# A change to a kernel

A Trainium2 kernel in raw Bass. Each change is traced through the code before it is run; then its result is given, and at the end why.

## The inputs

From the reference program:

~~~python
kernel_name = 'mk_dlrm_tower_d1_rec_r8_75e179'
~~~

The reference program's inputs, by name, type and shape:

~~~text
dense_ctx: float32 [2048, 16]
ids: int32 [2048, 40]
tbl_0: float32 [12500, 32]
tbl_1: float32 [125000, 32]
tbl_2: float32 [1000, 32]
tbl_3: float32 [1000, 32]
tbl_4: float32 [1250, 32]
tbl_5: float32 [1250, 32]
tbl_6: float32 [125000, 32]
tbl_7: float32 [1250, 32]
tbl_8: float32 [1250, 32]
tbl_9: float32 [1250, 32]
tbl_10: float32 [1250, 32]
tbl_11: float32 [12500, 32]
tbl_12: float32 [1000, 32]
tbl_13: float32 [1250, 32]
tbl_14: float32 [125000, 32]
tbl_15: float32 [1250, 32]
tbl_16: float32 [1250, 32]
tbl_17: float32 [1000, 32]
tbl_18: float32 [1250, 32]
tbl_19: float32 [1000, 32]
tbl_20: float32 [12500, 32]
tbl_21: float32 [12500, 32]
tbl_22: float32 [125000, 32]
tbl_23: float32 [12500, 32]
tbl_24: float32 [1000, 32]
tbl_25: float32 [1250, 32]
tbl_26: float32 [1250, 32]
tbl_27: float32 [125000, 32]
tbl_28: float32 [125000, 32]
tbl_29: float32 [12500, 32]
tbl_30: float32 [125000, 32]
tbl_31: float32 [1250, 32]
tbl_32: float32 [1000, 32]
tbl_33: float32 [1000, 32]
tbl_34: float32 [1000, 32]
tbl_35: float32 [1000, 32]
tbl_36: float32 [1000, 32]
tbl_37: float32 [1000, 32]
tbl_38: float32 [1000, 32]
tbl_39: float32 [1000, 32]
W_top1: float32 [32, 512]
b_top1: float32 [512]
W_top2: float32 [512, 256]
b_top2: float32 [256]
W_top3: float32 [256, 1]
L0_rec_W: float32 [780, 32, 32]
L0_rec_dense_w: float32 [780, 16]
L0_rec_dense_b: float32 [16]
L0_rec_gamma: float32 [16]
L0_rec_beta: float32 [16]
~~~

## The kernel

This version passes the check below.

~~~python
import concourse.bass as bass
import concourse.mybir as mybir
from concourse.alu_op_type import AluOpType as ALU
from contextlib import ExitStack
F32 = mybir.dt.float32
F32R = mybir.dt.float32r
I32 = mybir.dt.int32
BF16 = mybir.dt.bfloat16
FP16 = mybir.dt.float16
ACT = mybir.ActivationFunctionType
AX = mybir.AxisListType
FIELDS, EMB, DENSE, BATCH = 40, 32, 16, 2048
LN_EPS = 1e-3
SLOTS = 4
GROUPS = FIELDS // SLOTS
CB = 256
BT = CB // 128
CHUNKS = BATCH // CB
HID1, HID2 = 512, 256
M1, M2 = HID1 // 128, HID2 // 128
TILE = SLOTS * EMB
DIAG_B = 9 * EMB
PICKS = 5
PICK_STEPS = PICKS // SLOTS
PICKED_STEPS = -(-PICKS // SLOTS)
PICK_ROWS = 1000
PICK_P = 125
PICK_V = PICK_ROWS // PICK_P
PARTS = 3
TILES = BATCH // 128
LEAD = (0, 1, 2, 3, 3, 3, 2, 1, 1, 0)
MAX_LEAD = max(LEAD)
WSTAGE = 850
STAGE = 4 * WSTAGE
def position_order():
    return list(range(FIELDS))
def batches_of_chunk():
    out = []
    for step in range(GROUPS):
        q = GROUPS - 1 - step
        if step % 2:
            out.append(("diag", q, q, step))
        partners = [n for n in range(step) if step - n > LEAD[step]] \
            + [n for n in range(step + 1, GROUPS) if n - step <= LEAD[n]]
        out += [("full", q, GROUPS - 1 - other, step) for other in partners]
    return out
BATCHES = batches_of_chunk()
NB = len(BATCHES)
W_WIDTH = {"full": SLOTS * TILE, "diag": 2 * (TILE + DIAG_B)}
W_START = [sum(W_WIDTH[b[0]] for b in BATCHES[:n]) for n in range(NB + 1)]
W_COLS = W_START[-1]
PIECES = W_COLS // STAGE
assert PIECES * STAGE == W_COLS and NB == 50
DIAG_WINDOW = {1: 0, 2: 2, 3: 5}
DIAG_SOURCE = {1: 3, 2: 1, 3: 2}
def first_batch(step):
    return min([n for n, b in enumerate(BATCHES) if b[3] == step], default=None)
def last_batch(step):
    if step % 2 == 0:
        return first_batch(step + 1)
    return max(n for n, b in enumerate(BATCHES) if b[3] == step)
T_RING = 3
U_RING = 5
HOT_RING = 4
def slots_of_chunk(ring, swapped):
    turn, out = list(range(ring)), []
    for b in range(NB):
        out.append(turn.pop(1 if b in swapped else 0))
        turn.append(out[-1])
    assert turn == list(range(ring))
    return out
T_SLOT = slots_of_chunk(T_RING, (14, 30))
U_SLOT = slots_of_chunk(U_RING, ())
def slot_age(b, slots):
    return min(age for age in range(1, NB) if slots[(b - age) % NB] == slots[b])
PREP = {1: (None, None, None, None, 0, 1), 2: (None, None, 1, None, 4, 5), 3: (2, 2, 5, None, 7, 8),
        4: (6, 6, 9, 2, 10, 11), 5: (9, 9, 12, 6, 13, 14), 6: (12, 12, 15, 12, 16, 18),
        7: (17, 17, 20, 19, 21, 23), 8: (25, 26, 29, 26, 30, 31), 9: (33, 34, 36, 34, 37, 38),
        10: (35, 35, 39, 39, 41, 42), 11: (40, 40, 43, 40, None, None),
        12: (44, 44, None, 43, None, None), 13: (None, None, None, 48, None, None)}
HI, LO, AGAIN, COLS, STACK0, STACK1 = range(6)
MLP_KINDS = [("rows", 0)] + [("turn", 0)] + [("layer1", m) for m in range(M1)] \
    + [("layer2", m) for m in range(2 * M2)] + [("layer3", 0)]
MLP_STEPS = len(MLP_KINDS)
MLP_PLACES = ((3,), (20,), (22,), (24,), (25,), (27,), (28, 29), (32, 33), (35, 36), (44, 45), (46, 47))
MLP_START = {places[0]: n for n, places in enumerate(MLP_PLACES)}
MLP_END = {places[-1]: n for n, places in enumerate(MLP_PLACES)}
MLP_NEEDS = {"turn": 0, "layer1": 1, "layer2": 1 + M1, "layer3": MLP_STEPS - 2}
HSUM_AT = 2
LN_OPS = 10
ROOT_OP = 5
LN_AT = {5 + n + (2 if n > ROOT_OP else 0): n for n in range(LN_OPS)}
ROOT_AT = 5 + ROOT_OP + 1
INDEX_SPLIT = (PICK_STEPS + GROUPS) // 2
PIECE_AT = {0: 0, 1: 1, 2: 2, 3: 3, 4: 4}
FIRST_PIECES = len(PIECE_AT) + 1
DW_EARLY = NB * SLOTS - BATCH // DENSE
DW_LATE_AT = DW_EARLY // SLOTS
assert len(MLP_PLACES) == MLP_STEPS and max(LN_AT) < 20 and BATCH % DENSE == 0
def groups_for_batches():
    out, latest = {}, -1
    for b, (kind, q, k, _) in enumerate(BATCHES):
        need = GROUPS - 1 - min(q if kind == "diag" else k, k)
        if need > latest:
            out[b] = latest = need
    return out
COLS_FOR = groups_for_batches()
def steps_at(b, what):
    return [step for step, at in sorted(PREP.items()) if at[what] == b]
def side_uses(with_mlp, with_next):
    out = []
    for b in range(NB):
        if with_mlp and b in MLP_START:
            out.append(("mlp", MLP_START[b]))
        out += [("stack", step, half) for half in (0, 1) for step in steps_at(b, STACK0 + half)
                if step < GROUPS or with_next]
        out += [("cols", step) for step in steps_at(b, COLS) if step < GROUPS or with_next]
    return out
def picked_slots(step):
    return min(max(PICKS - SLOTS * step, 0), SLOTS)
GATHERED = [(step, r) for step in range(GROUPS) for r in range(picked_slots(step), SLOTS)]
def pick_field(t):
    return position_order()[SLOTS * (GROUPS - 1 - t // SLOTS) + t % SLOTS]
def pieces_before(b):
    return min(PIECES, -(-W_START[b + 1] // STAGE) + 2)
def tower(nc, ids, pick_ids, iota, scratch, dense_ctx, tables, w_pairs, dense_w, dense_b, gamma, beta, eye, group_sum,
          w1, b1, w2, b2, w3, out):
    order = position_order()
    ctx = ExitStack()
    with ctx:
        def sb(name, shape, dt=F32):
            return ctx.enter_context(nc.sbuf_tensor(name, shape, dt))
        def sem(name):
            return ctx.enter_context(nc.semaphore(name))
        w_stack = sb("w_stack", [128, W_COLS], F32R)
        w_raw = sb("w_raw", [128, 2, WSTAGE])
        w_high = sb("w_high", [128, 2, WSTAGE])
        dw = sb("dw", [128, NB * SLOTS, DENSE])
        index = sb("index", [128, len(GATHERED) * BT], I32)
        x_rows = sb("x_rows", [128, GROUPS, BT, TILE])
        x_halves = sb("x_halves", [128, 2, BT * SLOTS, 2, 2, EMB], F32R)
        x_stack = sb("x_stack", [128, 2, SLOTS, CB], F32R)
        x_cols = sb("x_cols", [128, 2 * GROUPS, CB])
        u = sb("u", [128, U_RING, SLOTS, CB])
        ident = sb("ident", [128, 128])
        ident_r = sb("ident_r", [128, 128], F32R)
        gsum = sb("gsum", [128, DENSE])
        ones = sb("ones", [1, 128])
        db_row = sb("db_row", [1, DENSE])
        gamma_b = sb("gamma_b", [128, DENSE])
        beta_b = sb("beta_b", [128, DENSE])
        w1_sb = sb("w1_sb", [2 * DENSE, HID1])
        w2_sb = sb("w2_sb", [128, M1, HID2])
        w3_sb = sb("w3_sb", [128, M2])
        b1_sb = sb("b1_sb", [128, M1])
        b2_sb = sb("b2_sb", [128, M2])
        h_rows = sb("h_rows", [128, BT, DENSE])
        ln_sum = sb("ln_sum", [128, BT])
        ln_mean = sb("ln_mean", [128, BT])
        ln_cent = sb("ln_cent", [128, BT, DENSE])
        ln_sq = sb("ln_sq", [128, BT, DENSE])
        ln_var = sb("ln_var", [128, BT])
        ln_ve = sb("ln_ve", [128, BT])
        ln_root = sb("ln_root", [128, BT])
        ln_rstd = sb("ln_rstd", [128, BT])
        ln_z = sb("ln_z", [128, BT, DENSE])
        ln_g = sb("ln_g", [128, BT, DENSE])
        z_rows = sb("z_rows", [128, BT, 2 * DENSE])
        hid = w_raw[:, :, :].rearrange("p a n -> p (a n)")
        hid1 = hid[:, 0:M1 * CB].rearrange("p (m n) -> p m n", m=M1)
        hid2 = hid[:, M1 * CB:(M1 + M2) * CB].rearrange("p (m n) -> p m n", m=M2)
        after_w = w_high[:, :, :].rearrange("p a n -> p (a n)")
        h_sums = after_w[:, 0:CB]
        z_cols = after_w[0:2 * DENSE, CB:2 * CB]
        y_row = after_w[0:1, 2 * CB:3 * CB]
        iota_sb = sb("iota_sb", [128, PICK_V])
        pool_cols = x_cols[0:PICK_P, :, :].rearrange("p a n -> p (a n)")
        n_parts = PICKS * PICK_V * PARTS * EMB
        parts = pool_cols[:, 0:n_parts // 2].bitcast(BF16).rearrange("p (t v s e) -> p t v s e", t=PICKS, v=PICK_V, s=PARTS)
        in_u = CB * SLOTS // (PICK_V * EMB)
        u_tables = u[0:PICK_P, U_RING - 1, :, :].rearrange("p a n -> p (a n)").rearrange(
            "p (t v e) -> p t v e", t=in_u, v=PICK_V)
        more_tables = pool_cols[:, n_parts // 2:n_parts // 2 + (PICKS - in_u) * PICK_V * EMB].rearrange(
            "p (t v e) -> p t v e", t=PICKS - in_u, v=PICK_V)
        pick_table = [u_tables[:, t] if t < in_u else more_tables[:, t - in_u] for t in range(PICKS)]
        assert n_parts // 2 + (PICKS - in_u) * PICK_V * EMB <= GROUPS * CB
        part_rest = x_rows[0:PICK_P, 0, :, :].rearrange("p b n -> p (b n)").rearrange("p (v e) -> p v e", v=PICK_V)
        picked = x_cols[:, GROUPS:2 * GROUPS, :].rearrange("p a n -> p (a n)").rearrange(
            "p (t r e) -> p t r e", t=TILES, r=PICKS)
        one_hot = [u[0:PICK_P, i, :, :].rearrange("p a n -> p (a n)").bitcast(BF16) for i in range(HOT_RING)]
        dw_flat = dw[:, :, :].rearrange("p t d -> p (t d)")
        dw_flat = dw_flat[:, DW_EARLY * DENSE:]
        pick_ids_sb = dw_flat[0:PICKS, 0:BATCH].bitcast(I32)
        wide_ids = [dw_flat[:, i * BATCH // 2:(i + 1) * BATCH // 2].bitcast(FP16) for i in range(2)]
        ids_r = w_stack[0:PICKS, W_COLS - BATCH:W_COLS]
        select_r = w_stack[0:PICKS, W_COLS - BATCH - PICKS * 128:W_COLS - BATCH].rearrange("k (t m) -> k t m", t=PICKS)
        assert BATCH + PICKS * 128 <= STAGE
        t_ps = ctx.enter_context(nc.psum_tensor("t_ps", [128, T_RING, SLOTS, CB], F32))
        side_ps = ctx.enter_context(nc.psum_tensor("side_ps", [128, 512], F32))
        h_ps = ctx.enter_context(nc.psum_tensor("h_ps", [128, 512], F32))
        picks_ps = t_ps[:, 0:2, :, :].rearrange("p a r n -> p (a r n)").rearrange("p (k n) -> p k n", k=4)
        picks_ps = picks_ps[:, :, 0:4 * PARTS * EMB].rearrange("p k (t s e) -> p k t s e", t=4, s=PARTS)
        wide_ps = t_ps[:, 2, :, :].rearrange("p r n -> p (r n)")
        def start_ps(n):
            return last_ps(n)
        def last_ps(n):
            flat = t_ps[:, :, :, :].rearrange("p a r n -> p (a r n)")
            at = n % (2 * T_RING) * 512
            return flat[:, at:at + 512]
        index_hi, index_lo = sem("index_hi"), sem("index_lo")
        gathered = [sem(f"gathered{s}") for s in range(GROUPS)]
        staged = [sem(f"staged{i}") for i in range(2)]
        w_in = [sem(f"w_in{i}") for i in range(2)]
        dw_in, dw_late_in, ident_in, mlp_in = sem("dw_in"), sem("dw_late_in"), sem("ident_in"), sem("mlp_in")
        gather_turn, index_turn = sem("gather_turn"), sem("index_turn")
        pick_ids_in, tables_in, iota_in = sem("pick_ids_in"), sem("tables_in"), sem("iota_in")
        ids_ok, wide_mm, wide_ok = sem("ids_ok"), sem("wide_mm"), sem("wide_ok")
        part_h, part_hr, part_m, part_l = sem("part_h"), sem("part_hr"), sem("part_m"), sem("part_l")
        hot, hot_used, pick_high, pick_add, pick_sum = sem("hot"), sem("hot_used"), sem("pick_high"), sem("pick_add"), sem("pick_sum")
        stored = sem("stored")
        picked_in = [sem(f"picked_in{s}") for s in range(PICKED_STEPS)]
        rows_moved = sem("rows_moved")
        dense_in, y_out = sem("dense_in"), sem("y_out")
        w_hi, w_lo = sem("w_hi"), sem("w_lo")
        x_hi, x_lo, x_dup = sem("x_hi"), sem("x_lo"), sem("x_dup")
        cols_tp, stack_tp = sem("cols_tp"), sem("stack_tp")
        cols_ok, stack_ok = sem("cols_ok"), sem("stack_ok")
        t_ok, u_ok, summed = sem("t_ok"), sem("u_ok"), sem("summed")
        h_out = sem("h_out")
        memset_ok = sem("memset_ok")
        mlp_mm, mlp_act, ln_op, root = sem("mlp_mm"), sem("mlp_act"), sem("ln_op"), sem("root")
        block = ctx.enter_context(nc.Block())
        small = [(gsum[:, :], group_sum), (db_row[:, :], dense_b), (gamma_b[:, :], gamma.to_broadcast([128, DENSE])),
                 (beta_b[:, :], beta.to_broadcast([128, DENSE])), (w1_sb[:, :], w1),
                 (w2_sb[:, :, :], w2.rearrange("(k p) n -> p k n", p=128)),
                 (w3_sb[:, :], w3), (b1_sb[:, :], b1), (b2_sb[:, :], b2)]
        def batch_no(c, b):
            return c * NB + b + 1
        def group_no(c, step):
            return c * GROUPS + step + 1
        def stack_no(c, step, half):
            return 2 * (c * GROUPS + step) + half + 1
        def mlp_no(c, n):
            return c * MLP_STEPS + n + 1
        def first(c):
            return isinstance(c, int) and c == 0
        def rows_in(c, step):
            return 16 * BT * (SLOTS - picked_slots(step)) * (c + 1)
        @block.gpsimd
        def _(pool):
            def gather(c, step):
                if step == PICK_STEPS:
                    pool.wait_ge(index_hi, 16 * (c + 1))
                if step == INDEX_SPLIT:
                    pool.wait_ge(index_lo, 16 * (c + 1))
                if not isinstance(c, int):
                    pool.wait_ge(stack_tp, stack_no(c - 1, step, 1))
                    pool.sem_inc(gather_turn, 1)
                for r in range(picked_slots(step), SLOTS):
                    table = tables[order[SLOTS * (GROUPS - 1 - step) + r]]
                    for bt in range(BT):
                        n = GATHERED.index((step, r)) * BT + bt
                        pool.indirect_dma_start(
                            x_rows[:, step, bt, r * EMB:(r + 1) * EMB], None, table,
                            bass.IndirectOffsetOnAxis(ap=index[:, n:n + 1], axis=0),
                        ).then_inc(gathered[step], 16)
            for step in range(PICK_STEPS, GROUPS):
                gather(0, step)
            with pool.Fori(1, CHUNKS) as c:
                for step in range(PICK_STEPS, GROUPS):
                    gather(c, step)
        @block.sync
        def _(sp):
            half = GATHERED.index((INDEX_SPLIT, 0)) * BT
            def load_indices(c, lo):
                if not isinstance(c, int) or c > 0:
                    for step in range(INDEX_SPLIT, GROUPS) if lo else range(PICK_STEPS, INDEX_SPLIT):
                        sp.wait_ge(gathered[step], rows_in(c - 1, step))
                        if step < PICKED_STEPS:
                            sp.sem_inc(index_turn, 1)
                src = ids[bass.ds(c, 1)].rearrange("a p n -> p (a n)")
                part = slice(half, None) if lo else slice(0, half)
                sp.dma_start(index[:, part], src[:, part]).then_inc(index_lo if lo else index_hi, 16)
            def load_piece(n):
                if n >= 2:
                    sp.wait_ge(w_in[n % 2], 256 * (n // 2))
                sp.dma_start(w_raw[:, n % 2, :], w_pairs[n]).then_inc(staged[n % 2], 16)
            def copy_piece(n):
                sp.wait_ge(w_lo, n + 1)
                if n == PIECES - 1:
                    sp.wait_ge(wide_ok, 4 * PICKS)
                for quarter in range(4):
                    if quarter == 2 and 1 <= n < PIECES - 1:
                        load_piece(n + 1)
                    at = n * STAGE + quarter * WSTAGE
                    for part in range(4):
                        half_of = w_high[:, n % 2, :] if part < 2 else w_raw[:, n % 2, :]
                        sp.dma_start(w_stack[part * EMB:(part + 1) * EMB, at:at + WSTAGE].bitcast(F32),
                                     half_of[quarter * EMB:(quarter + 1) * EMB, :]).then_inc(w_in[n % 2], 16)
            def load_picked(c):
                sp.wait_ge(stack_tp, stack_no(c - 1, PICKED_STEPS - 1, 1))
                for step in range(PICKED_STEPS):
                    src = scratch[step][:, bass.ds(c, 1)].rearrange("p a b n -> p (a b) n")
                    sp.dma_start(x_rows[:, step, :, 0:picked_slots(step) * EMB], src).then_inc(picked_in[step], 16)
            def load_dense_w(tiles, done):
                for s in range(SLOTS):
                    sp.dma_start(dw[s * EMB:(s + 1) * EMB, tiles, :],
                                 dense_w[s:s + 1, tiles].to_broadcast([EMB, tiles.stop - tiles.start, DENSE]))\
                      .then_inc(done, 16)
            load_indices(0, 0)
            sp.dma_start(pick_ids_sb, pick_ids).then_inc(pick_ids_in, 16)
            sp.dma_start(ident[:, :], eye).then_inc(ident_in, 16)
            for t in range(PICKS):
                sp.dma_start(pick_table[t], tables[pick_field(t)].rearrange("(p v) e -> p v e", v=PICK_V))\
                  .then_inc(tables_in, 16)
                if t == 0:
                    sp.dma_start(iota_sb[:, :], iota).then_inc(iota_in, 16)
            load_indices(0, 1)
            load_piece(0)
            load_piece(1)
            load_dense_w(slice(0, DW_EARLY), dw_in)
            for n in range(FIRST_PIECES - 1):
                copy_piece(n)
                if n == 2:
                    load_indices(1, 0)
            sp.wait_ge(pick_sum, 2 * PICKS)
            for step in range(PICKED_STEPS):
                fields = slice(step * SLOTS, step * SLOTS + picked_slots(step))
                sp.dma_start(scratch[step].rearrange("p c b n -> p (c b) n"),
                             picked[:, :, fields, :].rearrange("p t r e -> p t (r e)")).then_inc(stored, 16)
            copy_piece(FIRST_PIECES - 1)
            sp.wait_ge(hot, PICK_V * PICKS)
            load_dense_w(slice(DW_EARLY, NB * SLOTS), dw_late_in)
            sp.wait_ge(stored, 16 * PICKED_STEPS)
            load_picked(1)
            load_indices(1, 1)
            for n in range(FIRST_PIECES, PIECES):
                copy_piece(n)
            for dst, src in small:
                sp.dma_start(dst, src).then_inc(mlp_in, 16)
            with sp.Fori(2, CHUNKS) as c:
                load_indices(c, 0)
                load_indices(c, 1)
                load_picked(c)
        @block.scalar
        def _(act):
            def split_piece(n):
                act.wait_ge(staged[n % 2], 16 * (n // 2 + 1))
                nc.scalar.activation(w_high[:, n % 2, :].bitcast(F32R), w_raw[:, n % 2, :], ACT.Copy).then_inc(w_hi, 1)
            def widen_ids(t):
                if t >= 2:
                    act.wait_ge(hot, PICK_V * (t - 1))
                for k in range(4):
                    act.wait_ge(wide_mm, 4 * t + k + 1)
                    nc.scalar.activation(wide_ids[t % 2][:, k * 512:(k + 1) * 512],
                                         wide_ps[:, (k % 2) * 512:(k % 2 + 1) * 512], ACT.Copy).then_inc(wide_ok, 1)
            def high_part(t):
                act.wait_ge(tables_in, 16 * PICKS)
                nc.scalar.activation(parts[:, t, :, 0, :], pick_table[t], ACT.Copy).then_inc(part_h, 1)
            def middle_part(t):
                act.wait_ge(part_hr, t + 1)
                nc.scalar.activation(parts[:, t, :, 1, :], part_rest, ACT.Copy).then_inc(part_m, 1)
            def high_picked(t):
                act.wait_ge(hot_used, PICK_V * (t + 1))
                own = picked[:, :, t, :].rearrange("p (k t) e -> p k t e", k=4)
                for i in range(2):
                    ks = slice(2 * i, 2 * i + 2)
                    nc.scalar.activation(own[:, ks], picks_ps[:, ks, :, 0, :], ACT.Copy).then_inc(pick_high, 1)
            def high_half(c, step):
                own = x_halves[:, step % 2]
                rows = x_rows[:, step % GROUPS, :, :].rearrange("p b (s e) -> p (b s) e", e=EMB)
                if first(c) and step < PICKED_STEPS:
                    act.wait_ge(rows_moved, step + 1)
                if step % GROUPS < PICKED_STEPS and not (first(c) and step < GROUPS):
                    act.wait_ge(picked_in[step % GROUPS], 16 * (c + step // GROUPS))
                if step % GROUPS >= PICK_STEPS:
                    act.wait_ge(gathered[step % GROUPS], rows_in(c + step // GROUPS, step % GROUPS))
                if not first(c) or step >= 2:
                    act.wait_ge(stack_tp, stack_no(c, step - 2, 1))
                nc.scalar.activation(own[:, :, :, 0, :],
                                     rows.unsqueeze(2).to_broadcast([128, BT * SLOTS, 2, EMB]),
                                     ACT.Copy).then_inc(x_hi, 1)
            def low_again(c, step):
                own = x_halves[:, step % 2]
                act.wait_ge(x_lo, group_no(c, step))
                nc.scalar.activation(own[:, :, 1, 1, :], own[:, :, 0, 1, :],
                                     ACT.Copy).then_inc(x_dup, 1)
            def cols_out(c, step, parity, ps):
                block_no = (parity if step < GROUPS else 1 - parity) * GROUPS + GROUPS - 1 - step % GROUPS
                act.wait_ge(cols_tp, group_no(c, step))
                nc.scalar.activation(x_cols[:, bass.ds(block_no, 1), :].rearrange("p a n -> p (a n)"),
                                     ps[:, 0:CB], ACT.Copy).then_inc(cols_ok, 1)
            def stack_out(c, step, half, ps):
                act.wait_ge(stack_tp, stack_no(c, step, half))
                if half == 0 and (not first(c) or step >= 2):
                    act.wait_ge(t_ok, batch_no(c, last_batch(step - 2) if step >= 2
                                               else last_batch(step - 2 + GROUPS) - NB))
                nc.scalar.activation(x_stack[:, step % 2, 2 * half:2 * half + 2, :],
                                     ps[:, :].rearrange("p (r n) -> p r n", r=2), ACT.Copy).then_inc(stack_ok, 1)
            def sums_out(c):
                act.wait_ge(summed, batch_no(c, NB - 1))
                nc.scalar.activation(h_sums[:, :], h_ps[:, 0:CB], ACT.Copy).then_inc(h_out, 1)
            def load_dense(c):
                act.dma_start(z_rows[:, :, DENSE:2 * DENSE],
                              dense_ctx[bass.ds(c, 1)].rearrange("a (b p) n -> p (a b) n", p=128))\
                   .then_inc(dense_in, 16)
            def norm_root(c):
                act.wait_ge(ln_op, c * LN_OPS + ROOT_OP + 1)
                nc.scalar.activation(ln_root[:, :], ln_ve[:, :], ACT.Sqrt).then_inc(root, 1)
            def mlp_step(c, n, ps):
                kind, m = MLP_KINDS[n]
                act.wait_ge(mlp_mm, mlp_no(c, n))
                if kind == "rows":
                    op = nc.scalar.activation(h_rows[:, :, :], ps[:, 0:BT * DENSE]
                                              .rearrange("p (b d) -> p b d", d=DENSE), ACT.Copy)
                elif kind == "turn":
                    op = nc.scalar.activation(z_cols[:, :], ps[0:2 * DENSE, 0:CB], ACT.Copy)
                elif kind == "layer1":
                    op = nc.scalar.activation(hid1[:, m, :], ps[:, 0:CB], ACT.Relu, bias=b1_sb[:, m:m + 1])
                elif kind == "layer2":
                    at = m % 2 * 128
                    op = nc.scalar.activation(hid2[:, m // 2, at:at + 128], ps[:, 0:128], ACT.Relu,
                                              bias=b2_sb[:, m // 2:m // 2 + 1])
                else:
                    op = nc.scalar.activation(y_row[:, :], ps[0:1, 0:CB], ACT.Copy)
                op.then_inc(mlp_act, 1)
                if kind == "layer3":
                    act.wait_ge(mlp_act, mlp_no(c, n))
                    act.dma_start(out[bass.ds(c, 1), :], y_row[:, :]).then_inc(y_out, 16)
            def chunk(c, parity, before, after):
                pieces = FIRST_PIECES
                for b in range(NB):
                    if before is None:
                        while pieces < pieces_before(b):
                            split_piece(pieces)
                            pieces += 1
                    elif b == HSUM_AT:
                        sums_out(before)
                        load_dense(before)
                    if before is not None and b == ROOT_AT:
                        norm_root(before)
                    if before is not None and b in MLP_END:
                        mlp_step(before, MLP_END[b], side_ps)
                    for half in (0, 1):
                        for step in steps_at(b, STACK0 + half):
                            if step < GROUPS or after is not None:
                                stack_out(c, step, half, side_ps)
                    for step in steps_at(b, HI):
                        if step < GROUPS or after is not None:
                            high_half(c, step)
                    for step in steps_at(b, COLS):
                        if step < GROUPS or after is not None:
                            cols_out(c, step, parity, side_ps)
                    for step in steps_at(b, AGAIN):
                        if step < GROUPS or after is not None:
                            low_again(c, step)
                if before is not None:
                    act.wait_ge(y_out, 16 * (before + 1))
            act.wait_ge(pick_ids_in, 16)
            nc.scalar.activation(ids_r, pick_ids_sb, ACT.Copy).then_inc(ids_ok, 1)
            act.wait_ge(ident_in, 16)
            nc.scalar.activation(select_r, ident[0:PICKS, 0:PICKS].unsqueeze(2).to_broadcast([PICKS, PICKS, 128]),
                                 ACT.Copy).then_inc(ids_ok, 1)
            nc.scalar.activation(ident_r[:, :], ident[:, :], ACT.Copy).then_inc(ids_ok, 1)
            act.wait_ge(ids_ok, 3)
            high_part(0)
            middle_part(0)
            widen_ids(0)
            for t in range(PICKS):
                if t + 1 < PICKS:
                    high_part(t + 1)
                if t >= 1:
                    high_picked(t - 1)
                if t + 1 < PICKS:
                    middle_part(t + 1)
                    widen_ids(t + 1)
                if t in PIECE_AT:
                    split_piece(PIECE_AT[t])
            high_picked(PICKS - 1)
            act.wait_ge(pick_sum, 2 * PICKS)
            for step in range(PICKED_STEPS):
                n = picked_slots(step)
                nc.scalar.activation(x_rows[:, step, :, 0:n * EMB],
                                     picked[:, 0:BT, step * SLOTS:step * SLOTS + n, :].rearrange("p b r e -> p b (r e)"),
                                     ACT.Copy).then_inc(rows_moved, 1)
            high_half(0, 0)
            high_half(0, 1)
            cols_out(0, 0, 0, start_ps(0))
            low_again(0, 0)
            cols_out(0, 1, 0, start_ps(1))
            for half in (0, 1):
                stack_out(0, 0, half, start_ps(MAX_LEAD + 1 + half))
            for step in range(2, MAX_LEAD + 1):
                cols_out(0, step, 0, start_ps(step))
            low_again(0, 1)
            high_half(0, 2)
            split_piece(FIRST_PIECES - 1)
            chunk(0, 0, None, 1)
            act.wait_ge(mlp_in, 16 * len(small))
            act.wait_ge(memset_ok, 3)
            nc.scalar.activation(ln_root[:, :], ln_ve[:, :], ACT.Sqrt)
            with act.Fori(1, CHUNKS - 1) as c:
                chunk(c, c % 2, c - 1, c + 1)
            chunk(CHUNKS - 1, (CHUNKS - 1) % 2, CHUNKS - 2, None)
            sums_out(CHUNKS - 1)
            load_dense(CHUNKS - 1)
            for n in range(MLP_STEPS):
                mlp_step(CHUNKS - 1, n, last_ps(n))
                if n == 0:
                    norm_root(CHUNKS - 1)
            act.wait_ge(y_out, 16 * CHUNKS)
        @block.vector
        def _(dve):
            def split_piece(n):
                dve.wait_ge(w_hi, n + 1)
                nc.vector.tensor_tensor(w_raw[:, n % 2, :].bitcast(F32R), w_raw[:, n % 2, :],
                                        w_high[:, n % 2, :].bitcast(F32R),
                                        ALU.subtract).then_inc(w_lo, 1)
            def split_table(t):
                dve.wait_ge(part_h, t + 1)
                if t >= 1:
                    dve.wait_ge(part_l, t)
                nc.vector.tensor_tensor(part_rest, pick_table[t], parts[:, t, :, 0, :],
                                        ALU.subtract).then_inc(part_hr, 1)
            def low_part(t):
                dve.wait_ge(part_m, t + 1)
                nc.vector.tensor_tensor(parts[:, t, :, 2, :], part_rest, parts[:, t, :, 1, :],
                                        ALU.subtract).then_inc(part_l, 1)
            def one_hots(t, v):
                n = t * PICK_V + v
                if n >= HOT_RING:
                    dve.wait_ge(hot_used, n - HOT_RING + 1)
                nc.vector.tensor_scalar(one_hot[n % HOT_RING], wide_ids[t % 2][0:PICK_P, :],
                                        iota_sb[0:PICK_P, v:v + 1], None, ALU.is_equal).then_inc(hot, 1)
            def sum_parts(t):
                own = picked[:, :, t, :].rearrange("p (k t) e -> p k t e", k=4)
                for i in range(2):
                    ks = slice(2 * i, 2 * i + 2)
                    dve.wait_ge(pick_high, 2 * t + i + 1)
                    nc.vector.tensor_tensor(own[:, ks], own[:, ks], picks_ps[:, ks, :, 1, :],
                                            ALU.add).then_inc(pick_add, 1)
                    dve.wait_ge(pick_add, 2 * t + i + 1)
                    nc.vector.tensor_tensor(own[:, ks], own[:, ks], picks_ps[:, ks, :, 2, :],
                                            ALU.add).then_inc(pick_sum, 1)
            def lo_half(c, step):
                own = x_halves[:, step % 2]
                rows = x_rows[:, step % GROUPS, :, :].rearrange("p b (s e) -> p (b s) e", e=EMB)
                dve.wait_ge(x_hi, group_no(c, step))
                nc.vector.tensor_tensor(own[:, :, 0, 1, :], rows,
                                        own[:, :, 0, 0, :], ALU.subtract).then_inc(x_lo, 1)
            def multiply(c, b, parity):
                kind, q, k, step = BATCHES[b]
                dve.wait_ge(t_ok, batch_no(c, b))
                if b in COLS_FOR:
                    dve.wait_ge(cols_ok, group_no(c, COLS_FOR[b]))
                if not first(c) or b >= slot_age(b, U_SLOT):
                    dve.wait_ge(summed, batch_no(c, b) - slot_age(b, U_SLOT))
                if kind == "full":
                    x = x_cols[:, bass.ds(parity * GROUPS + k, 1), :].to_broadcast([128, SLOTS, CB])
                    nc.vector.tensor_tensor(u[:, U_SLOT[b]], t_ps[:, T_SLOT[b]], x, ALU.mult).then_inc(u_ok, 1)
                else:
                    x = x_cols[:, bass.ds(parity * GROUPS + q, 2), :].unsqueeze(2).to_broadcast([128, 2, 2, CB])
                    nc.vector.tensor_tensor(u[:, U_SLOT[b]].rearrange("p (g a) n -> p g a n", a=2),
                                            t_ps[:, T_SLOT[b]].rearrange("p (g a) n -> p g a n", a=2),
                                            x, ALU.mult).then_inc(u_ok, 1)
            def over_rows(ap):
                return ap.unsqueeze(1).to_broadcast([128, BT, DENSE])
            def over_dense(ap):
                return ap.unsqueeze(2).to_broadcast([128, BT, DENSE])
            def norm_op(c, n):
                if n == 0:
                    dve.wait_ge(mlp_act, mlp_no(c, 0))
                else:
                    dve.wait_ge(ln_op, c * LN_OPS + n)
                if n == 0:
                    op = nc.vector.tensor_reduce(ln_sum[:, :], h_rows[:, :, :], AX.X, ALU.add)
                elif n == 1:
                    op = nc.vector.tensor_scalar(ln_mean[:, :], ln_sum[:, :], 1.0 / DENSE, None, ALU.mult)
                elif n == 2:
                    op = nc.vector.tensor_tensor(ln_cent[:, :, :], h_rows[:, :, :], over_dense(ln_mean[:, :]), ALU.subtract)
                elif n == 3:
                    op = nc.vector.tensor_tensor(ln_sq[:, :, :], ln_cent[:, :, :], ln_cent[:, :, :], ALU.mult)
                elif n == 4:
                    op = nc.vector.tensor_reduce(ln_var[:, :], ln_sq[:, :, :], AX.X, ALU.add)
                elif n == 5:
                    op = nc.vector.tensor_scalar(ln_ve[:, :], ln_var[:, :], 1.0 / DENSE, LN_EPS, ALU.mult, ALU.add)
                elif n == 6:
                    dve.wait_ge(root, c + 1)
                    op = nc.vector.reciprocal(ln_rstd[:, :], ln_root[:, :])
                elif n == 7:
                    op = nc.vector.tensor_tensor(ln_z[:, :, :], ln_cent[:, :, :], over_dense(ln_rstd[:, :]), ALU.mult)
                elif n == 8:
                    op = nc.vector.tensor_tensor(ln_g[:, :, :], ln_z[:, :, :], over_rows(gamma_b[:, :]), ALU.mult)
                else:
                    op = nc.vector.tensor_tensor(z_rows[:, :, 0:DENSE], ln_g[:, :, :], over_rows(beta_b[:, :]), ALU.add)
                op.then_inc(ln_op, 1)
            def chunk(c, parity, before, after):
                pieces = FIRST_PIECES
                for b in range(NB):
                    if before is None:
                        while pieces < pieces_before(b):
                            split_piece(pieces)
                            pieces += 1
                    multiply(c, b, parity)
                    if before is not None and b in LN_AT:
                        norm_op(before, LN_AT[b])
                    for step in steps_at(b, LO):
                        if step < GROUPS or after is not None:
                            lo_half(c, step)
            nc.vector.memset(h_ps[:, 0:CB], 0.0).then_inc(memset_ok, 1)
            nc.vector.memset(ones[:, :], 1.0).then_inc(memset_ok, 1)
            nc.vector.memset(ln_ve[:, :], 1.0).then_inc(memset_ok, 1)
            dve.wait_ge(iota_in, 16)
            split_table(0)
            low_part(0)
            for t in range(PICKS):
                dve.wait_ge(wide_ok, 4 * (t + 1))
                for v in range(PICK_V):
                    one_hots(t, v)
                    if v == 2 and t >= 1:
                        sum_parts(t - 1)
                    if v == 0 and t + 1 < PICKS:
                        split_table(t + 1)
                    if v == 4 and t + 1 < PICKS:
                        low_part(t + 1)
                    if v == 5 and t in PIECE_AT:
                        split_piece(PIECE_AT[t])
            sum_parts(PICKS - 1)
            for step in range(3):
                lo_half(0, step)
            split_piece(FIRST_PIECES - 1)
            chunk(0, 0, None, 1)
            dve.wait_ge(mlp_in, 16 * len(small))
            with dve.Fori(1, CHUNKS - 1) as c:
                chunk(c, c % 2, c - 1, c + 1)
            chunk(CHUNKS - 1, (CHUNKS - 1) % 2, CHUNKS - 2, None)
            for n in range(LN_OPS):
                norm_op(CHUNKS - 1, n)
        @block.tensor
        def _(pe):
            def side_free(c, use):
                if use[0] == "cols":
                    pe.wait_ge(cols_ok, group_no(c, use[1]))
                elif use[0] == "stack":
                    pe.wait_ge(stack_ok, stack_no(c, use[1], use[2]))
                else:
                    pe.wait_ge(mlp_act, mlp_no(c - 1, use[1]))
            def transpose_rows(c, step, ps):
                if first(c) and step < PICKED_STEPS:
                    pe.wait_ge(rows_moved, step + 1)
                if step % GROUPS < PICKED_STEPS and not (first(c) and step < GROUPS):
                    pe.wait_ge(picked_in[step % GROUPS], 16 * (c + step // GROUPS))
                if step % GROUPS >= PICK_STEPS:
                    pe.wait_ge(gathered[step % GROUPS], rows_in(c + step // GROUPS, step % GROUPS))
                for bt in range(BT):
                    last = nc.tensor.transpose(ps[:, bt * 128:(bt + 1) * 128], x_rows[:, step % GROUPS, bt, :],
                                               ident[:, :])
                last.then_inc(cols_tp, 1)
            def transpose_halves(c, step, half, ps):
                pe.wait_ge(x_dup, group_no(c, step))
                for r in (0, 1):
                    for bt in range(BT):
                        rows = x_halves[:, step % 2, bt * SLOTS + 2 * half + r].rearrange("p a h e -> p (a h e)")
                        at = r * CB + bt * 128
                        last = nc.tensor.transpose(ps[:, at:at + 128].bitcast(F32R), rows,
                                                   ident_r[:, :])
                last.then_inc(stack_tp, 1)
            def products(c, b, w_ready):
                kind, q, k, step = BATCHES[b]
                for n in range(max(w_ready - 2, 0), w_ready):
                    pe.wait_ge(w_in[n % 2], 256 * (n // 2 + 1))
                if b == first_batch(step):
                    pe.wait_ge(stack_ok, stack_no(c, step, 1))
                if not first(c) or b >= slot_age(b, T_SLOT):
                    pe.wait_ge(u_ok, batch_no(c, b) - slot_age(b, T_SLOT))
                w = W_START[b]
                if kind == "full":
                    for r in range(SLOTS):
                        last = nc.tensor.matmul(t_ps[:, T_SLOT[b], r], w_stack[:, w + r * TILE:w + (r + 1) * TILE],
                                                x_stack[:, step % 2, r], start=True, stop=True)
                else:
                    for g, group_step in enumerate((step, step - 1)):
                        own = x_stack[:, group_step % 2]
                        nc.tensor.matmul(t_ps[:, T_SLOT[b], 2 * g], w_stack[:, w:w + TILE], own[:, 0],
                                         start=True, stop=True)
                        for slot in (1, 2, 3):
                            at = w + TILE + DIAG_WINDOW[slot] * EMB
                            last = nc.tensor.matmul(t_ps[:, T_SLOT[b], 2 * g + 1], w_stack[:, at:at + TILE],
                                                    own[:, DIAG_SOURCE[slot]], start=slot == 1, stop=slot == 3)
                        w += TILE + DIAG_B
                last.then_inc(t_ok, 1)
            def sums(c, b):
                pe.wait_ge(u_ok, batch_no(c, b))
                if first(c) and b == DW_LATE_AT:
                    pe.wait_ge(dw_late_in, 16 * SLOTS)
                if b == 0 and (not isinstance(c, int) or c > 0):
                    pe.wait_ge(h_out, c)
                for r in range(SLOTS):
                    last = nc.tensor.matmul(h_ps[32 * r:32 * r + DENSE, 0:CB], dw[:, b * SLOTS + r, :],
                                            u[:, U_SLOT[b], r], start=b == 0, stop=b == NB - 1)
                last.then_inc(summed, 1)
            def mlp_step(c, n, ps, share=0, shares=1):
                kind, m = MLP_KINDS[n]
                if n >= 1 and share == 0:
                    pe.wait_ge(mlp_act, mlp_no(c, MLP_NEEDS[kind]))
                if kind == "rows":
                    pe.wait_ge(h_out, c + 1)
                    for bt in range(BT):
                        dst = ps[:, bt * DENSE:(bt + 1) * DENSE]
                        nc.tensor.matmul(dst, h_sums[:, bt * 128:(bt + 1) * 128], gsum[:, :], start=True, stop=False)
                        last = nc.tensor.matmul(dst, ones[:, :], db_row[:, :], start=False, stop=True)
                elif kind == "turn":
                    pe.wait_ge(ln_op, (c + 1) * LN_OPS)
                    pe.wait_ge(dense_in, 16 * (c + 1))
                    for bt in range(BT):
                        last = nc.tensor.transpose(ps[0:2 * DENSE, bt * 128:(bt + 1) * 128],
                                                   z_rows[:, bt, :], ident[:, :])
                elif kind == "layer1":
                    last = nc.tensor.matmul(ps[:, 0:CB], w1_sb[:, m * 128:(m + 1) * 128], z_cols[:, :],
                                            start=True, stop=True)
                elif kind == "layer2":
                    at = m % 2 * 128
                    for k in range(share * M1 // shares, (share + 1) * M1 // shares):
                        last = nc.tensor.matmul(ps[:, 0:128], w2_sb[:, k, m // 2 * 128:(m // 2 + 1) * 128],
                                                hid1[:, k, at:at + 128], start=k == 0, stop=k == M1 - 1)
                else:
                    for k in range(share * M2 // shares, (share + 1) * M2 // shares):
                        last = nc.tensor.matmul(ps[0:1, 0:CB], w3_sb[:, k:k + 1], hid2[:, k, :],
                                                start=k == 0, stop=k == M2 - 1)
                if share == shares - 1:
                    last.then_inc(mlp_mm, 1)
            def chunk(c, before, after):
                uses = side_uses(before is not None, after is not None)
                def take(*use):
                    n = uses.index(use)
                    if n > 0:
                        side_free(c, uses[n - 1])
                def side_work(b):
                    if before is not None:
                        for n, places in enumerate(MLP_PLACES):
                            if b == places[0]:
                                take("mlp", n)
                            if b in places:
                                mlp_step(before, n, side_ps, places.index(b), len(places))
                    for half in (0, 1):
                        for step in steps_at(b, STACK0 + half):
                            if step < GROUPS or after is not None:
                                take("stack", step, half)
                                transpose_halves(c, step, half, side_ps)
                    for step in steps_at(b, COLS):
                        if step < GROUPS or after is not None:
                            take("cols", step)
                            transpose_rows(c, step, side_ps)
                if before is None:
                    pe.wait_ge(memset_ok, 3)
                pe.wait_ge(cols_ok, group_no(c, MAX_LEAD))
                for b in range(0, NB, 2):
                    for ahead in (b, b + 1):
                        products(c, ahead, -(-W_START[ahead + 1] // STAGE) if before is None else 0)
                    if b != HSUM_AT:
                        side_work(b)
                    for n in (b - 3, b - 2):
                        if n >= 0:
                            sums(c, n)
                        elif before is not None:
                            sums(before, NB + n)
                        if b == HSUM_AT and n < 0:
                            side_work(b)
                    side_work(b + 1)
            def spread_ids(t, ks):
                for k in ks:
                    if 4 * t + k >= 2:
                        pe.wait_ge(wide_ok, 4 * t + k - 1)
                    nc.tensor.matmul(wide_ps[:, (k % 2) * 512:(k % 2 + 1) * 512], select_r[:, t, :],
                                     ids_r[:, k * 512:(k + 1) * 512], start=True, stop=True).then_inc(wide_mm, 1)
            def pick(t):
                if t + 1 < PICKS:
                    spread_ids(t + 1, (0, 1))
                pe.wait_ge(part_l, t + 1)
                for v in range(PICK_V):
                    n = t * PICK_V + v
                    pe.wait_ge(hot, n + 1)
                    rows = parts[:, t, v].rearrange("p s e -> p (s e)")
                    for i in range(TILES):
                        if v == 0 and t >= 1 and i % (TILES // 2) == 0:
                            pe.wait_ge(pick_sum, 2 * t - 1 + i // (TILES // 2))
                        last = nc.tensor.matmul(picks_ps[:, i // 4, i % 4].rearrange("p s e -> p (s e)"),
                                                one_hot[n % HOT_RING][:, i * 128:(i + 1) * 128], rows,
                                                start=v == 0 and i % 4 == 0, stop=v == PICK_V - 1 and i % 4 == 3)
                    last.then_inc(hot_used, 1)
                    if v == 0 and t + 1 < PICKS:
                        spread_ids(t + 1, (2, 3))
            pe.wait_ge(ids_ok, 3)
            spread_ids(0, range(4))
            for t in range(PICKS):
                pick(t)
            for step in range(MAX_LEAD + 1):
                transpose_rows(0, step, start_ps(step))
            for half in (0, 1):
                transpose_halves(0, 0, half, start_ps(MAX_LEAD + 1 + half))
            pe.wait_ge(dw_in, 16 * SLOTS)
            chunk(0, None, 1)
            pe.wait_ge(mlp_in, 16 * len(small))
            with pe.Fori(1, CHUNKS - 1) as c:
                chunk(c, c - 1, c + 1)
            chunk(CHUNKS - 1, CHUNKS - 2, None)
            for b in range(NB - 3, NB):
                sums(CHUNKS - 1, b)
            for n in range(MLP_STEPS):
                mlp_step(CHUNKS - 1, n, last_ps(n))
def pair_layout():
    out = []
    for b, (kind, q, k, _) in enumerate(BATCHES):
        w = W_START[b]
        if kind == "full":
            for r in range(SLOTS):
                for s in range(SLOTS):
                    out.append((w + r * TILE + s * EMB, b * SLOTS + r, s, SLOTS * q + r, SLOTS * k + s))
        else:
            for g in range(2):
                base = SLOTS * (q + g)
                for s in (1, 2, 3):
                    out.append((w + s * EMB, b * SLOTS + 2 * g, s, base, base + s))
                for s in (1, 2, 3):
                    at = w + TILE + (DIAG_WINDOW[s] + s) * EMB
                    out.append((at, b * SLOTS + 2 * g + 1, s, base + DIAG_SOURCE[s], base + s))
                w += TILE + DIAG_B
    return out
def kernel(**inputs):
    import numpy as np
    import concourse.bacc as bacc
    from concourse.bass_utils import run_bass_kernel_spmd
    arr = {k: np.asarray(v) for k, v in inputs.items()}
    order = position_order()
    w_in, dense_in = arr["L0_rec_W"], arr["L0_rec_dense_w"]
    w_pairs = np.zeros((EMB, W_COLS), np.float32)
    pick_fields = [pick_field(t) for t in range(PICKS)]
    assert all(arr[f"tbl_{f}"].shape == (PICK_ROWS, EMB) for f in pick_fields)
    dense_w = np.zeros((SLOTS, NB * SLOTS, DENSE), np.float32)
    for col, tile, slot, i, j in pair_layout():
        fi, fj = order[i], order[j]
        lo, hi = min(fi, fj), max(fi, fj)
        pair = lo * (FIELDS - 1) - lo * (lo - 1) // 2 + hi - lo - 1
        w_pairs[:, col:col + EMB] = w_in[pair] if fi < fj else w_in[pair].T
        dense_w[slot, tile] = dense_in[pair]
    fields = [order[SLOTS * (GROUPS - 1 - step) + r] for step, r in GATHERED]
    ids = arr["ids"][:, fields].reshape(CHUNKS, BT, 128, len(fields)).transpose(0, 2, 3, 1)
    ids = np.ascontiguousarray(ids.reshape(CHUNKS, 128, len(fields) * BT))
    w_pairs = w_pairs.reshape(EMB, PIECES, 4, WSTAGE).transpose(1, 2, 0, 3).reshape(PIECES, 128, WSTAGE)
    data = {
        "ids": ids,
        "pick_ids": arr["ids"][:, pick_fields].T,
        "iota": np.minimum(np.arange(128)[:, None] * PICK_V + np.arange(PICK_V), PICK_ROWS).astype(np.float32),
        "dense_ctx": arr["dense_ctx"].reshape(CHUNKS, CB, DENSE),
        **{f"tbl_{f}": arr[f"tbl_{f}"] for f in range(FIELDS)},
        "w_pairs": w_pairs,
        "dense_w": dense_w,
        "dense_b": arr["L0_rec_dense_b"].reshape(1, DENSE),
        "gamma": arr["L0_rec_gamma"].reshape(1, DENSE),
        "beta": arr["L0_rec_beta"].reshape(1, DENSE),
        "eye": np.eye(128, dtype=np.float32),
        "group_sum": np.tile(np.eye(32, DENSE, dtype=np.float32), (SLOTS, 1)),
        "w1": arr["W_top1"],
        "b1": np.ascontiguousarray(arr["b_top1"].reshape(M1, 128).T),
        "w2": arr["W_top2"],
        "b2": np.ascontiguousarray(arr["b_top2"].reshape(M2, 128).T),
        "w3": np.ascontiguousarray(arr["W_top3"].reshape(M2, 128).T),
    }
    nc = bacc.Bacc("TRN2", target_bir_lowering=False, num_devices=1)
    arrays, aps = {}, {}
    for name, a in data.items():
        arrays[f"in_{name}"] = np.ascontiguousarray(a)
        aps[name] = nc.dram_tensor(f"in_{name}", a.shape, mybir.dt.from_np(a.dtype), kind="ExternalInput").ap()
    out = nc.dram_tensor("out", (CHUNKS, CB), F32, kind="ExternalOutput").ap()
    scratch = [nc.dram_tensor(f"scratch{step}", (128, CHUNKS, BT, picked_slots(step) * EMB), F32, kind="Internal").ap()
               for step in range(PICKED_STEPS)]
    tower(nc, aps["ids"], aps["pick_ids"], aps["iota"], scratch, aps["dense_ctx"], [aps[f"tbl_{f}"] for f in range(FIELDS)], aps["w_pairs"],
          aps["dense_w"], aps["dense_b"], aps["gamma"], aps["beta"], aps["eye"], aps["group_sum"],
          aps["w1"], aps["b1"], aps["w2"], aps["b2"], aps["w3"], out)
    r = run_bass_kernel_spmd(nc, [arrays], core_ids=[0])
    return r.results[0]["out"].reshape(BATCH, 1)
~~~

## The check

Each version is built for the chip and then run in the instruction-level simulator with its race detector on. The run must end, and the outputs must be finite and agree with the reference within bounds. A version can fail by a data race, a semaphore race, a deadlock, NaN or inf, wrong values, a read of memory that it has not written, or a refusal by the build. The simulator fills memory that was never written with NaN and refuses most reads of bytes that still belong to an earlier tile. The race detector takes semaphore waits and drains, with what follows from them, as order. Queue order serves between TensorE's matmuls and transposes, except in the row-tile case below; on another engine it does not order a compute instruction's write after an earlier compute instruction's read, whatever the distance. It also counts as data races, when nothing orders them, two engines on one PSUM bank and 32-partition quadrant, reads included; two matmuls from different row tiles of one tiling mode into one bank and quadrant; and two Pool instructions in which different Q7 cores both read or both write the same 16 partitions, the cores being counted from each operand's start partition. A wait on an engine's compute instruction covers its earlier compute instructions. Most reads of SBUF or PSUM bytes last written under another tensor's name are refused, padding included.

## Change 1, to the kernel above

~~~diff
--- before.py
+++ after.py
@@ -82,7 +82,7 @@
 MLP_KINDS = [("rows", 0)] + [("turn", 0)] + [("layer1", m) for m in range(M1)] \
     + [("layer2", m) for m in range(2 * M2)] + [("layer3", 0)]
 MLP_STEPS = len(MLP_KINDS)
-MLP_PLACES = ((3,), (20,), (22,), (24,), (25,), (27,), (28, 29), (32, 33), (35, 36), (44, 45), (46, 47))
+MLP_PLACES = ((3,), (20,), (22,), (24,), (27,), (28,), (32, 33), (35, 36), (44, 45), (46, 47), (49,))
 MLP_START = {places[0]: n for n, places in enumerate(MLP_PLACES)}
 MLP_END = {places[-1]: n for n, places in enumerate(MLP_PLACES)}
 MLP_NEEDS = {"turn": 0, "layer1": 1, "layer2": 1 + M1, "layer3": MLP_STEPS - 2}
~~~

### Trace

1. The diff has one hunk, the tuple `MLP_PLACES`. Entries 0–3 stay at 3, 20, 22, 24. Layer1 m=2 and m=3 move from 25 and 27 to 27 and 28. Layer2 moves from (28,29), (32,33), (35,36), (44,45) to (32,33), (35,36), (44,45), (46,47). Layer3 moves from (46,47) to (49,). `MLP_START`, `MLP_END`, `side_uses`, PE `side_work` and the ACT `chunk` follow. The buffers touched are `side_ps`, `hid1`, `hid2` and `y_row`; the semaphores are `mlp_mm`, `mlp_act` and `y_out`.

2. Does the count hold? There are 11 entries, and `MLP_STEPS` is 1+1+4+4+1 = 11, so the assert `len(MLP_PLACES) == MLP_STEPS` holds. A single place gives `share=0, shares=1`: layer3 then runs k in range(0,2), with `start` at k=0 and `stop` at k=1, and `last.then_inc(mlp_mm, 1)` fires once.

3. Could a two-place step be broken by another use of `side_ps`? The STACK0, STACK1 and COLS entries of `PREP` use b = 0, 1, 2, 4–8, 10–14 (without 9), 16, 18, 19, 21, 23, 26, 30, 31, 34, 37–43 and 48. The MLP places 27, 28, 32, 33, 35, 36, 44–47 and 49 are all outside that set. No intruder falls between 32 and 33, or in the other pairs. Closed.

4. Data needs inside a chunk: layer2 waits `mlp_act` for `MLP_NEEDS` 1+M1 = 5, which is layer1 m=3, evacuated by ACT at b=28; layer2 starts at 32. Layer3 waits for step 9, evacuated at 47. PE and ACT keep the same order of uses, so no cycle arises here. For layer3, `take("mlp", 10)` waits on the preceding use: `("cols", 13)` in loop trips, `("mlp", 9)` in the last chunk. Both are reachable.

5. `hid1` and `hid2` lifetimes: the next overwrite of `hid1` is ACT at b=22 of the next chunk, after `act.wait_ge(mlp_mm, ...)` for a later PE matmul. `y_row` is held until `act.wait_ge(y_out, 16 * (before + 1))` at the chunk end. These close.

6. What frees `side_ps` across the chunk boundary? `take` says `if n > 0: side_free(c, uses[n - 1])`, so the first use of a chunk waits on nothing there. That first use is `("stack", 1, 0)` at b=0, because `MLP_START` has no 0 and `PREP[1]` has STACK0 = 0. Formerly the last use was `("cols", 13)` at b=48. The chunk start covers it: `pe.wait_ge(cols_ok, group_no(c, MAX_LEAD))` is c·10+4, and `group_no(c-1, 13)` is (c-1)·10+14, the same number. Now the last use is `("mlp", 10)` at b=49.

7. Is there another path from the ACT layer3 read to the PE transpose? Take loop trip c=1 followed by c=2.
   - At b=49 of c=1, PE runs layer3 for chunk 0 into `ps[0:1, 0:CB]`. ACT waits `mlp_mm` 11, then runs `nc.scalar.activation(y_row[:, :], ps[0:1, 0:CB], ACT.Copy)` and increments `mlp_act` to 11.
   - In c=2, PE waits `cols_ok` ≥ 24. That increment comes from ACT at b=48, which precedes the layer3 copy.
   - `products(2, 0)` waits `stack_ok` for `stack_no(2,0,1)` = 42, produced as step 10 half 1 at b=42 of c=1. It also waits `u_ok`.
   - `products(2, 1)` adds another `u_ok` wait.
   - `transpose_halves(2, 1, 0)` waits `x_dup` ≥ 22, produced by `low_again(1, 11)` at b=43.

8. Does `u_ok` bring in the layer3 copy through VectorE? `multiply` waits `t_ok`, `cols_ok` and `summed`; `norm_op` waits `mlp_act` only for step 0 (rows) and `root`; `lo_half` waits `x_hi`, whose last one in c=1 is at b=40. None comes from ACT after b=48. The next PE wait on `mlp_act` is for `turn` at b=20, too late. The suspicion stands.

9. The transposes write `ps[:, at:at+128]` for `at` = 0, 128, 256, 384, all 128 partitions of the `side_ps` bank. The ACT copy reads partition 0, columns 0–255, of the same bank. The Trainium skill's PSUM page says the engines need a semaphore guard per bank and quadrant, and that TensorE against a ScalarE read there collides. TensorE queue order covers only its own matmul before its transpose.

10. The pattern repeats at each loop boundary and from c=6 into the unrolled chunk 7. The tail after chunk 7 uses `last_ps(n)` in `t_ps`, so it is not another instance. Chunk 0 has no MLP.

11. One fault was found, present on every schedule as a missing order: the ACT read of layer3 in `side_ps` against the next chunk's first transposes. No deadlock or build refusal precedes it. The forecast is a data race on PSUM; wrong output would be only a possible consequence.

Verdict before the run: it fails with a data race (chance of passing: 4 in 100).

### Result

The version failed with a data race.

~~~text
PsumBankConflict: PSUM bank conflict (core 0): Activation READ(side_ps) and the earlier PE WRITE(side_ps) both use PSUM bank 6, partitions 0-31, and nothing orders them: the earlier instruction is PE instruction #1744 and engine Activation is only synchronized with PE instructions through #1732.
Prior Instruction I-4212 :  PE Matmult out=[dt.float32r@side_ps_set+384:[[512, 128], [1, 128]]] in=[dt.float32r@ident_r_set:[[128, 128], [1, 128]], dt.float32r@x_halves_set+1664:[[2048, 128], [1, 128]]] start_tensor_calc=True stop_tensor_calc=True is_transpose=True tile_size=(128, 128) tile_position=(0, 0)  update:S[stack_tp]++1
Current Instruction I-1467 : ACT Activation wait:S[mlp_mm]>=R[Activation_tmp_1464] out=[dt.float32@w_high_set+512:[[1700, 1], [1, 256]]] in=[dt.float32@side_ps_set:[[512, 1], [1, 256]], 0, 1, 0] func=ActivationFunctionType.Copy  update:S[mlp_act]++1
~~~

## Trying a fix

Steps 6, 7 and 9 found it. PE #1744 is the last transpose of `("stack", 1, 0)` (`side_ps+384`, `x_halves+1664`), unordered with I-1467, the layer3 `ACT.Copy`. `take` guards nothing at `n == 0`; the first use needs the previous chunk's final `mlp_act` count.

~~~diff
--- before.py
+++ after.py
@@ -736,4 +736,6 @@
                     if n > 0:
                         side_free(c, uses[n - 1])
+                    elif before is not None:
+                        pe.wait_ge(mlp_act, before * MLP_STEPS)
                 def side_work(b):
                     if before is not None:
~~~

The layer3 copy in chunk c-1 brings `mlp_act` to 11·(c-1), which is `before * MLP_STEPS`: 0 at c=1, 11 at c=2, 66 at c=7. The first transposes now follow that read. ACT makes this increment before it needs anything of chunk c, and layer3's inputs precede it on PE, so no cycle appears. The remaining risks are another fault hidden behind this one and the zero-valued wait in the first loop trip. Chance of passing: 93 in 100.

The patched version passed the check.

The run bears out the missing order: with a wait on `mlp_act` at a chunk's first use of `side_ps`, the check passes, though the patched version was not run on a chip. The patch cures the fault and keeps all the places of the change. It gives up letting those transposes start before the layer3 copy has ended. The same wait at PE's chunk entry would also serve, but would hold `products` back too.

## Why change 1 failed

Before the change layer3 ended at place 47, so `("cols", 13)` at 48 was the last use of `side_ps`, and the `cols_ok` wait at chunk entry covered its reader and all earlier ones.

Rule: the check counts two engines on one bank and quadrant with no order. The PSUM page of the Trainium skill agrees: a TensorE write against a ScalarE read there collides and can return wrong data. On a chip the transposes may also overwrite the layer3 result before it is copied (not run).

The trace in hindsight. Steps 6 and 7 decided it: the empty wait at the chunk's first use, and `cols_ok` ≥ 24 being met at b=48. Step 8 has two false statements. "whose last one in c=1 is at b=40": `PREP[12]` puts HI at 44. "The next PE wait on `mlp_act` is for `turn` at b=20": `take("stack", 2, 0)` at b=4 already waits through `side_free` on `("mlp", 0)`, value 12 when c=2. The first comes before 48 and the second after the transposes of b=0, so the finding stands. The message settles the open doubt whether VectorE or another path might order the copy before the transposes: none does.

To carry over. When uses of a shared PSUM bank are moved within a repeating schedule, check which use comes last, and whether the wait guarding the first use of the next repetition covers that last reader.
